# Merging the triangular-inverse stage into the chunk preparation generator and repacing the software pipeline

A Trainium2 kernel in Tile, reviewed for correctness before it was run.

## The reference

~~~python
import numpy as np
import jax
import jax.numpy as jnp
def _softmax(x, axis=-1):
    return jax.nn.softmax(x, axis=axis)
def _gelu(x):
    return jax.nn.gelu(x, approximate=True)
def _silu(x):
    return jax.nn.silu(x)
def _sigmoid(x):
    return jax.nn.sigmoid(x)
def _layernorm(x, axis=-1, eps=1e-05):
    m = jnp.mean(x, axis=axis, keepdims=True)
    v = jnp.var(x, axis=axis, keepdims=True)
    return (x - m) / jnp.sqrt(v + eps)
def _scatter_add(tgt, idx, src, axis=0):
    return tgt.at[idx].add(src)
def _segment_sum(src, seg, n):
    return jax.ops.segment_sum(src, seg, n)
kernel_name = 'mk_seq_postln_d1_jaxref_r2_3c4de4'
def setup_inputs(seed: int=0):
    np.random.seed(seed)
    _w = jnp.asarray
    def _L0_attn_setup():
        import jax, jax.numpy as jnp
        import numpy as np
        B, S, D_IN, D_H = (8, 1024, 512, 512)
        LR = 0.01
        key = jax.random.key(seed)
        ks = jax.random.split(key, 6)
        return {'in_seq': jax.random.normal(ks[0], (B, S, D_IN), jnp.float32), 'theta_K': jax.random.normal(ks[1], (D_H, D_IN), jnp.float32) * 0.02, 'theta_V': jax.random.normal(ks[2], (D_H, D_IN), jnp.float32) * 0.02, 'theta_Q': jax.random.normal(ks[3], (D_H, D_IN), jnp.float32) * 0.02, 'W0': jax.random.normal(ks[4], (D_H, D_H), jnp.float32) * 0.02, 'b0': jnp.zeros((D_H,), jnp.float32)}
    _L0_attn_in = _L0_attn_setup()
    def _L0_ffn_setup():
        import jax, jax.numpy as jnp
        import numpy as np
        E = 8
        K = 2
        key = jax.random.key(seed)
        ks = jax.random.split(key, 8)
        B, T, d = (4, 1024, 512)
        h = 4 * d // E
        s = 0.02
        X = jax.random.normal(ks[0], (B, T, d), jnp.float32)
        routing_W = jax.random.normal(ks[1], (E, d), jnp.float32) * s
        expert_bias = jnp.zeros((E,), jnp.float32)
        sW1 = jax.random.normal(ks[2], (d, h), jnp.float32) * s
        sb1 = jnp.zeros((h,), jnp.float32)
        sW2 = jax.random.normal(ks[3], (h, d), jnp.float32) * s
        sb2 = jnp.zeros((d,), jnp.float32)
        rW1 = jax.random.normal(ks[4], (E, d, h), jnp.float32) * s
        rb1 = jnp.zeros((E, h), jnp.float32)
        rW2 = jax.random.normal(ks[5], (E, h, d), jnp.float32) * s
        rb2 = jnp.zeros((E, d), jnp.float32)
        return dict(X=X, routing_W=routing_W, expert_bias=expert_bias, sW1=sW1, sb1=sb1, sW2=sW2, sb2=sb2, rW1=rW1, rb1=rb1, rW2=rW2, rb2=rb2)
    _L0_ffn_in = _L0_ffn_setup()
    _d = {'L0_attn_in_seq': _L0_attn_in['in_seq'], 'L0_attn_theta_K': _L0_attn_in['theta_K'], 'L0_attn_theta_V': _L0_attn_in['theta_V'], 'L0_attn_theta_Q': _L0_attn_in['theta_Q'], 'L0_attn_W0': _L0_attn_in['W0'], 'L0_attn_b0': _L0_attn_in['b0'], 'L0_ffn_routing_W': _L0_ffn_in['routing_W'], 'L0_ffn_expert_bias': _L0_ffn_in['expert_bias'], 'L0_ffn_sW1': _L0_ffn_in['sW1'], 'L0_ffn_sb1': _L0_ffn_in['sb1'], 'L0_ffn_sW2': _L0_ffn_in['sW2'], 'L0_ffn_sb2': _L0_ffn_in['sb2'], 'L0_ffn_rW1': _L0_ffn_in['rW1'], 'L0_ffn_rb1': _L0_ffn_in['rb1'], 'L0_ffn_rW2': _L0_ffn_in['rW2'], 'L0_ffn_rb2': _L0_ffn_in['rb2']}
    _x0 = _d['L0_attn_in_seq']
    _d['L0_attn_in_seq'] = jax.random.normal(jax.random.fold_in(jax.random.key(seed), 1), (2, 4096, 512), dtype=_x0.dtype)
    del _x0
    return _d
def reference(L0_attn_in_seq, L0_attn_theta_K, L0_attn_theta_V, L0_attn_theta_Q, L0_attn_W0, L0_attn_b0, L0_ffn_routing_W, L0_ffn_expert_bias, L0_ffn_sW1, L0_ffn_sb1, L0_ffn_sW2, L0_ffn_sb2, L0_ffn_rW1, L0_ffn_rb1, L0_ffn_rW2, L0_ffn_rb2):
    def _L0_attn_ref(in_seq, theta_K, theta_V, theta_Q, W0, b0):
        import jax, jax.numpy as jnp
        import numpy as np
        B, S, D_IN, D_H = (8, 1024, 512, 512)
        LR = 0.01
        d_h = W0.shape[0]
        K = jnp.einsum('bsd,ed->bse', in_seq, theta_K)
        V = jnp.einsum('bsd,ed->bse', in_seq, theta_V)
        Q = jnp.einsum('bsd,ed->bse', in_seq, theta_Q)
        def step(carry, kvq):
            W, b = carry
            k, v, q = kvq
            pred = W @ k + b
            g = 2.0 / d_h * (pred - v)
            W = W - LR * jnp.outer(g, k)
            b = b - LR * g
            out = W @ q + b
            return ((W, b), out)
        def run_seq(k_s, v_s, q_s):
            _, ys = jax.lax.scan(step, (W0, b0), (k_s, v_s, q_s))
            return ys
        return jax.vmap(run_seq)(K, V, Q)
    def _L0_ffn_ref(X, routing_W, expert_bias, sW1, sb1, sW2, sb2, rW1, rb1, rW2, rb2):
        import jax, jax.numpy as jnp
        import numpy as np
        E = 8
        K = 2
        B, T, d = X.shape
        shared = jax.nn.silu(X @ sW1 + sb1) @ sW2 + sb2
        logits = jnp.einsum('btd,ed->bte', X, routing_W) + expert_bias
        activation = jnp.sqrt(jax.nn.softplus(logits))
        top_vals, top_idx = jax.lax.top_k(activation, K)
        combine = jnp.sum(jax.nn.one_hot(top_idx, E, dtype=X.dtype) * top_vals[..., None], axis=-2)
        Xf = X.reshape(-1, d)
        cf = combine.reshape(-1, E)
        hdn = jax.nn.silu(jnp.einsum('nd,edh->enh', Xf, rW1) + rb1[:, None, :])
        y = jnp.einsum('enh,ehd->end', hdn, rW2) + rb2[:, None, :]
        routed = jnp.einsum('ne,end->nd', cf, y).reshape(B, T, d)
        return shared + routed
    x = L0_attn_in_seq
    x = _layernorm(x + _L0_attn_ref(x, L0_attn_theta_K, L0_attn_theta_V, L0_attn_theta_Q, L0_attn_W0, L0_attn_b0), axis=-1)
    x = _layernorm(x + _L0_ffn_ref(x, L0_ffn_routing_W, L0_ffn_expert_bias, L0_ffn_sW1, L0_ffn_sb1, L0_ffn_sW2, L0_ffn_sb2, L0_ffn_rW1, L0_ffn_rb1, L0_ffn_rW2, L0_ffn_rb2), axis=-1)
    return x
_drawn_inputs = setup_inputs
def setup_inputs(seed=0):
    import zlib
    import numpy as np
    out = dict(_drawn_inputs(seed))
    spreads = {'L0_attn_b0': (0.0, 0.1),
     'L0_ffn_expert_bias': (0.0, 0.1),
     'L0_ffn_sb1': (0.0, 0.506),
     'L0_ffn_sb2': (0.0, 0.1),
     'L0_ffn_rb1': (0.0, 0.324),
     'L0_ffn_rb2': (0.0, 0.1)}
    factors = {'L0_attn_theta_K': 3.154, 'L0_attn_theta_V': 3.217}
    for name, (base, spread) in spreads.items():
        noise = np.random.default_rng([zlib.crc32(name.encode()), seed]).standard_normal(out[name].shape)
        drawn = base * np.exp(spread * noise) if base else spread * noise
        out[name] = jnp.asarray(drawn.astype(out[name].dtype))
    for name, factor in factors.items():
        out[name] = (out[name] * factor).astype(out[name].dtype)
    return out
~~~

## The kernel before

This version passed the check below.

~~~python
from contextlib import ExitStack
import concourse.bass as bass
import concourse.tile as tile
from concourse import mybir
from concourse.masks import make_identity
from concourse._compat import with_exitstack
F32 = mybir.dt.float32
BF16 = mybir.dt.bfloat16
I32 = mybir.dt.int32
AF = mybir.ActivationFunctionType
ALU = mybir.AluOpType
AX = mybir.AxisListType
P = 128
LR = 0.01
EPS = 1e-5
SB = 32
HB = SB // 2
NB = P // SB
K = 2
GROUPS = (23, 8)
NW = 3
KQ_PACE, X_PACE, C_PACE = 1.0, 0.5, 5.0
PREP, INVERT = 12.0, 95.0
SKIP = 1 << 20
PSUM = bass.MemoryType.PSUM
def interleave(parts):
    live = [[0.0, total, gen] for total, gen in parts]
    while live:
        part = min(live, key=lambda p: p[0] / p[1])
        try:
            part[0] += next(part[2])
        except StopIteration:
            live.remove(part)
def part_of(gen, amount):
    done = 0.0
    while done < amount:
        try:
            n = next(gen)
        except StopIteration:
            return
        done += n
        yield n
def tile_order(n):
    starts = [0]
    for i in range(NW - 1):
        starts.append(starts[-1] + len(range(i, n, NW)))
    return [starts[k % NW] + k // NW for k in range(n)]
def held(gen, amount):
    yield amount
    yield from gen
@with_exitstack
def postln_block(ctx: ExitStack, tc: tile.TileContext, x, xT, thK, thV, thQ, w0, b0, masks, blk,
                 unit, order, rw, eb, w1s, b1s, w2s, b2s, b2e, wcat, out):
    nc = tc.nc
    B, S, D = x.shape
    NCH = S // P
    DC = D // P
    E = rw.shape[1]
    HF = w1s.shape[1]
    HC = HF // P
    T = B * P
    O2, OB1, OB2 = DC * HF, DC * HF + HC * D, DC * HF + HC * D + HC
    WROW = OB2 + D
    assert sum(GROUPS) == NCH - 1 and wcat.shape[1] == WROW
    BETA = 2.0 * LR / D
    const = ctx.enter_context(tc.tile_pool(name="const", bufs=1))
    xtp = ctx.enter_context(tc.tile_pool(name="xtp", bufs=2))
    xp = ctx.enter_context(tc.tile_pool(name="xp", bufs=3))
    kqp = ctx.enter_context(tc.tile_pool(name="kqp", bufs=2))
    prepp = ctx.enter_context(tc.tile_pool(name="prepp", bufs=2))
    stepp = ctx.enter_context(tc.tile_pool(name="stepp", bufs=2))
    ytp = ctx.enter_context(tc.tile_pool(name="ytp", bufs=1))
    hp = ctx.enter_context(tc.tile_pool(name="hp", bufs=1))
    gp = ctx.enter_context(tc.tile_pool(name="gp", bufs=2))
    cp = ctx.enter_context(tc.tile_pool(name="cp", bufs=2))
    plp = ctx.enter_context(tc.tile_pool(name="plp", bufs=1))
    sm = ctx.enter_context(tc.tile_pool(name="sm", bufs=2))
    invp = ctx.enter_context(tc.tile_pool(name="invp", bufs=1))
    dram = ctx.enter_context(tc.tile_pool(name="dram", bufs=2, space=bass.MemoryType.DRAM))
    ps_p = ctx.enter_context(tc.tile_pool(name="ps_p", bufs=2, space=PSUM))
    ps_s = ctx.enter_context(tc.tile_pool(name="ps_s", bufs=3, space=PSUM))
    ps_f = ctx.enter_context(tc.tile_pool(name="ps_f", bufs=3, space=PSUM))
    xT_t, x_t = {}, {}
    def load_xT(c):
        xT_t[c] = xtp.tile([P, DC, B, P], F32, tag="xT", name=f"xT_{c}")
        nc.sync.dma_start(out=xT_t[c], in_=xT[c])
    def load_x(c):
        x_t[c] = xp.tile([P, B, D], F32, tag="x", name=f"x_{c}")
        nc.sync.dma_start(out=x_t[c],
                          in_=x[:, c * P:(c + 1) * P, :].rearrange("s p d -> p s d"))
    load_xT(0)
    def weight(src, name):
        t = const.tile([P, DC, D], F32, tag=name, name=name)
        nc.sync.dma_start(out=t, in_=src.rearrange("(c p) e -> p c e", p=P))
        return t
    thK_sb = weight(thK, "thK")
    thQ_sb = weight(thQ, "thQ")
    ident = const.tile([P, P], F32, tag="ident", name="ident")
    make_identity(nc, ident)
    ones = const.tile([P, P], F32, tag="ones", name="ones")
    nc.gpsimd.memset(ones, 1.0)
    mask = const.tile([P, 2, P], F32, tag="mask", name="mask")
    nc.sync.dma_start(out=mask, in_=masks)
    blk_sb = const.tile([P, NB], F32, tag="blk", name="blk")
    nc.sync.dma_start(out=blk_sb, in_=blk)
    unit_sb = const.tile([P, 2, SB], F32, tag="unit", name="unit")
    nc.sync.dma_start(out=unit_sb, in_=unit)
    load_xT(1)
    nthV_sb = weight(thV, "thV")
    nc.scalar.mul(nthV_sb, nthV_sb, -1.0)
    W = []
    brep = []
    for s in range(B):
        W.append(weight(w0, f"W{s}"))
        bt = const.tile([P, D], F32, tag=f"brep{s}", name=f"brep{s}")
        nc.sync.dma_start(out=bt, in_=b0.partition_broadcast(P))
        brep.append(bt)
    load_x(0)
    load_x(1)
    rw_sb = const.tile([P, DC, E], F32, tag="rw", name="rw")
    nc.sync.dma_start(out=rw_sb, in_=rw.rearrange("(c p) e -> p c e", p=P))
    eb_sb = const.tile([P, E], F32, tag="eb", name="eb")
    nc.sync.dma_start(out=eb_sb, in_=eb.partition_broadcast(P))
    b1_sb = const.tile([P, HC], F32, tag="b1", name="b1")
    nc.sync.dma_start(out=b1_sb, in_=b1s)
    b2_sb = const.tile([P, D], F32, tag="b2", name="b2")
    nc.sync.dma_start(out=b2_sb, in_=b2s.partition_broadcast(P))
    b1e_sb = const.tile([P, E, HC], F32, tag="b1e", name="b1e")
    nc.sync.dma_start(out=b1e_sb, in_=wcat[:, OB1:OB2].rearrange("(e p) h -> p e h", p=P))
    w1_sb = const.tile([P, DC, HF], F32, tag="w1", name="w1")
    nc.sync.dma_start(out=w1_sb, in_=w1s.rearrange("(c p) h -> p c h", p=P))
    w2_sb = const.tile([P, HC, D], F32, tag="w2", name="w2")
    nc.sync.dma_start(out=w2_sb, in_=w2s.rearrange("(c p) d -> p c d", p=P))
    wbuf = []
    for i in range(NW):
        wbuf.append(const.tile([P, WROW], F32, tag=f"wb{i}", name=f"wb{i}"))
    lower = const.tile([P, E, E], F32, tag="lower", name="lower")
    nc.vector.memset(lower, 0.0)
    for e in range(1, E):
        nc.vector.memset(lower[:, e, 0:e], 1.0)
    def counted(name, n, step, base=0, per_partition=0):
        i = plp.tile([P, n], I32, tag="iota", name=f"i_{name}")
        nc.gpsimd.iota(i, pattern=[[step, n]], base=base, channel_multiplier=per_partition)
        t = const.tile([P, n], F32, tag=name, name=name)
        nc.vector.tensor_copy(t, i)
        return t
    NGM = max(GROUPS)
    NTM = K * B * NGM + E - 1
    row_p = counted("row_p", 1, 0, 0, 1)
    time_p = const.tile([P, len(GROUPS)], F32, tag="time_p", name="time_p")
    nc.sync.dma_start(out=time_p, in_=order[:, 0:P].rearrange("g p -> p g"))
    by_128 = counted("by_128", B * NGM, P)
    code = counted("code", B * NGM, P, 0, 1)
    kk = const.tile([P, K, E], F32, tag="kk", name="kk")
    for k in range(K):
        nc.vector.memset(kk[:, k, :], float(k))
    before = const.tile([P, P], BF16, tag="before", name="before")
    nc.vector.tensor_tensor(before, mask[:, 1, :], ident, ALU.subtract)
    ones16 = const.tile([P, P], BF16, tag="ones16", name="ones16")
    nc.vector.memset(ones16, 1.0)
    class Group:
        def __init__(self, g, c0, n):
            self.g, self.c0, self.n = g, c0, n
            self.rows = n * T
            self.cap = self.rows
            self.tiles = K * self.rows // P + E - 1
            self.order = tile_order(self.tiles)
        def begin(self):
            g = self.g
            def d(tag, shape):
                return dram.tile(shape, F32, tag=f"{tag}{g}", name=f"{tag}{g}", bufs=1)
            self.y, self.base = d("gy", [self.rows, D]), d("gb", [self.rows, D])
            self.tables = [d(f"gt{i}", [E * self.cap, 1]) for i in range(B * K)]
            self.ex = d("ge", [self.tiles * P, D])
            zero = plp.tile([P, E * self.cap // P], F32, tag="big", name=f"zero{g}")
            nc.vector.memset(zero, 0.0)
            for table in self.tables:
                nc.sync.dma_start(out=table.rearrange("(p n) o -> p (n o)", p=P), in_=zero)
            def t(tag, shape, dt=F32):
                return plp.tile(shape, dt, tag=f"{tag}{g}", name=f"{tag}{g}")
            i = plp.tile([P, E], I32, tag="iota", name=f"i_first{g}")
            nc.gpsimd.iota(i, pattern=[[self.cap, E]], base=0, channel_multiplier=0)
            self.first = t("first", [P, E])
            nc.vector.tensor_copy(self.first, i)
            self.next = t("next", [P, E])
            nc.vector.tensor_copy(self.next, self.first)
            self.cw = t("cw", [P, self.n, B, K])
            self.row = t("row", [P, self.n, B, K])
            self.widx = t("widx", [P, self.tiles], I32)
            self.gidx = t("gidx", [P, self.tiles], I32)
            self.sidx = t("sidx", [P, self.n, B, K], I32)
    groups, of_step = [], {}
    for g, n in enumerate(GROUPS):
        groups.append(Group(g, sum(GROUPS[:g]), n))
        for i in range(n):
            of_step[groups[g].c0 + i] = groups[g]
    def layernorm(t, tag, c, s, scalar=False):
        st = sm.tile([P, 6], F32, tag=tag + "st", name=f"{tag}st_{c}_{s}")
        nc.vector.bn_stats(st, t[:, s, :])
        mv = sm.tile([P, 2], F32, tag=tag + "mv", name=f"{tag}mv_{c}_{s}", bufs=3)
        nc.vector.bn_aggr(mv, st)
        rstd = sm.tile([P, 1], F32, tag=tag + "rs", name=f"{tag}rs_{c}_{s}", bufs=3)
        nc.vector.tensor_scalar(rstd, mv[:, 1:2], EPS, None, ALU.add)
        nc.scalar.activation(rstd, rstd, AF.Sqrt)
        yield
        nc.vector.reciprocal(rstd, rstd)
        if scalar:
            shift = sm.tile([P, 1], F32, tag=tag + "sh", name=f"{tag}sh_{c}_{s}")
            nc.vector.tensor_scalar(shift, mv[:, 0:1], rstd, -1.0, ALU.mult, ALU.mult)
            nc.scalar.activation(t[:, s, :], t[:, s, :], AF.Identity, bias=shift, scale=rstd)
        else:
            nc.vector.tensor_scalar(t[:, s, :], t[:, s, :], mv[:, 0:1], rstd,
                                    ALU.subtract, ALU.mult)
        yield
    prepared = {}
    def prep(c):
        xt = xT_t[c]
        KQ = kqp.tile([P, DC, B, 2, P], F32, tag="kq", name=f"kq_{c}")
        for j, th in enumerate((thK_sb, thQ_sb)):
            for ec in range(0, DC, 2):
                ps = ps_p.tile([P, 2, B, P], F32, tag="pp", name=f"pkq_{c}_{j}_{ec}")
                for i in range(2):
                    for dc in range(DC):
                        nc.tensor.matmul(
                            ps[:, i].rearrange("p s t -> p (s t)"),
                            th[:, dc, (ec + i) * P:(ec + i + 1) * P],
                            xt[:, dc].rearrange("p s t -> p (s t)"),
                            start=(dc == 0), stop=(dc == DC - 1))
                    yield KQ_PACE
                for i in range(2):
                    nc.scalar.copy(KQ[:, ec + i, :, j, :], ps[:, i])
        A1 = prepp.tile([P, B, P], F32, tag="A1", name=f"A1_{c}", bufs=1)
        AQ = prepp.tile([P, B, P], F32, tag="AQ", name=f"AQ_{c}")
        for s in range(B):
            ps = ps_p.tile([P, 2, P], F32, tag="pp", name=f"pa_{c}_{s}")
            for ec in range(DC):
                nc.tensor.matmul(ps.rearrange("p j t -> p (j t)"), KQ[:, ec, s, 0, :],
                                 KQ[:, ec, s].rearrange("p j t -> p (j t)"),
                                 start=(ec == 0), stop=(ec == DC - 1))
            nc.vector.tensor_scalar(A1[:, s, :], ps[:, 0, :], 1.0, -BETA, ALU.add, ALU.mult)
            nc.vector.scalar_tensor_tensor(AQ[:, s, :], ps[:, 1, :], 1.0, mask[:, 1, :],
                                           ALU.add, ALU.mult)
            yield KQ_PACE
        dL = dram.tile([NB, B, SB, SB], F32, tag="dL", name=f"dL_{c}")
        for q in range(NB):
            r = slice(q * SB, (q + 1) * SB)
            nc.sync.dma_start(out=dL[q].rearrange("s i j -> i s j"), in_=A1[r, :, r])
        M = A1
        nc.gpsimd.tensor_tensor(M, A1, mask[:, 0:1, :].broadcast_to([P, B, P]), ALU.mult)
        L = invp.tile([P, SB, SB], F32, tag="L", name=f"L_{c}")
        for q in range(NB):
            nc.sync.dma_start(
                out=L[q * SB:(q + 1) * SB].rearrange("p i j -> p (i j)"),
                in_=dL[q].rearrange("s i j -> s (i j)")[None].broadcast_to([HB, B, SB * SB]))
        X = invp.tile([P, 2, SB], F32, tag="X", name=f"X_{c}")
        nc.gpsimd.tensor_copy(X, unit_sb)
        prepared[c] = KQ, AQ, M, L, X
    def invert(c):
        M, L, X = prepared[c][2:]
        for j in range(SB - 1):
            for h in range(2):
                if j >= h * HB:
                    nc.vector.scalar_tensor_tensor(X[:, h, j + 1:], L[:, j + 1:, j],
                                                   X[:, h, j:j + 1], X[:, h, j + 1:],
                                                   ALU.mult, ALU.add)
            if j % 2 == 1 or j >= HB:
                yield X_PACE
        dX = dram.tile([NB, 2, HB * B, SB], F32, tag="dX", name=f"dX_{c}")
        for q in range(NB):
            nc.sync.dma_start(out=dX[q].rearrange("h p i -> p h i"), in_=X[q * SB:(q + 1) * SB])
        CT = invp.tile([P, B, SB], F32, tag="CT", name=f"CT_{c}")
        nc.sync.dma_start(out=CT, in_=dX.rearrange("q h (k s) i -> (q h k) s i", s=B))
        yield C_PACE
        C = invp.tile([P, B, SB], F32, tag="C", name=f"C_{c}")
        nc.vector.transpose(C.rearrange("p s j -> p (s j)"), CT.rearrange("p s j -> p (s j)"))
        DD = []
        for n, t in (("D", C), ("DT", CT)):
            d = prepp.tile([P, B, NB, SB], F32, tag=n, name=f"{n}_{c}", bufs=1)
            nc.vector.tensor_tensor(d, t[:, :, None, :].broadcast_to([P, B, NB, SB]),
                                    blk_sb[:, None, :, None].broadcast_to([P, B, NB, SB]),
                                    ALU.mult)
            DD.append(d.rearrange("p s q j -> p s (q j)"))
        prepared[c] = *prepared[c][:2], M, DD[0], DD[1]
        yield 1.0
    def join(c):
        M, D_, DT = prepared.pop(c)[2:]
        ps = ps_p.tile([P, B, P], F32, tag="pp", name=f"pn_{c}")
        for s in range(B):
            nc.tensor.matmul(ps[:, s, :], M[:, s, :], D_[:, s, :], start=True, stop=True)
        N = prepp.tile([P, B, P], F32, tag="N", name=f"N_{c}", bufs=1)
        nc.scalar.copy(N, ps)
        yield None
        Z = DT
        for l in range(1, NB):
            ps = ps_p.tile([P, B, P], F32, tag="pp", name=f"pz_{c}_{l}")
            for s in range(B):
                nc.tensor.matmul(ps[:, s, :], N[:, s, :], Z[:, s, :], start=True, stop=True)
            Z = prepp.tile([P, B, P], F32, tag="Z", name=f"Z_{c}_{l}", bufs=2)
            nc.vector.tensor_tensor(Z, ps, DT, ALU.add)
            yield Z
    normed = {}
    def step(c):
        KQ, AQ = prepared[c][:2]
        xt, xc = xT_t.pop(c), x_t.pop(c)
        y = xc
        R, F, K, norm = [], [], [], []
        for s in range(B):
            ps = ps_s.tile([P, D], F32, tag="ps", name=f"pr_{c}_{s}")
            for dc in range(DC):
                nc.tensor.matmul(ps, xt[:, dc, s, :], nthV_sb[:, dc, :],
                                 start=(dc == 0), stop=False)
                if dc % 2 == 1:
                    if s > 0:
                        Y = next(levels)
                    yield 2.0
            for ec in range(DC):
                nc.tensor.matmul(ps, KQ[:, ec, s, 0, :], W[s][:, ec, :],
                                 start=False, stop=(ec == DC - 1))
                if ec == 1:
                    if s > 0:
                        Y = next(levels)
                    yield 2.0
            r = stepp.tile([P, D], F32, tag="R", name=f"R_{c}_{s}")
            nc.vector.tensor_tensor(r, ps, brep[s], ALU.add)
            R.append(r)
            nc.gpsimd.tensor_tensor(xc[:, s, :], xc[:, s, :], brep[s], ALU.add)
            if s == 0:
                levels = join(c)
            else:
                Y = next(levels)
            yield 2.5
        for s in range(B):
            ps = ps_s.tile([P, DC, P], F32, tag="ps", name=f"pk_{c}_{s}")
            for ec in range(DC):
                nc.tensor.transpose(ps[:, ec, :], KQ[:, ec, s, 0, :], ident)
            k = stepp.tile([P, DC, P], F32, tag="K", name=f"K_{c}_{s}")
            nc.scalar.copy(k, ps)
            K.append(k)
        yield 2.0
        for s in range(B):
            ps = ps_s.tile([P, D], F32, tag="ps", name=f"pe_{c}_{s}")
            nc.tensor.matmul(ps, Y[:, s, :], R[s], start=True, stop=True)
            f = stepp.tile([P, D], F32, tag="F", name=f"F_{c}_{s}")
            nc.scalar.mul(f, ps, -BETA)
            F.append(f)
            yield 1.0
        for s in range(B):
            ps = ps_s.tile([P, D], F32, tag="ps", name=f"po_{c}_{s}")
            for ec in range(DC):
                nc.tensor.matmul(ps, KQ[:, ec, s, 1, :], W[s][:, ec, :],
                                 start=(ec == 0), stop=False)
                if ec == 1:
                    yield 2.0
            nc.tensor.matmul(ps, AQ[:, s, :], F[s], start=False, stop=True)
            nc.vector.tensor_tensor(y[:, s, :], ps, xc[:, s, :], ALU.add)
            yield 3.0
            for ec in range(DC):
                ps = ps_s.tile([P, D], F32, tag="ps", name=f"pw_{c}_{s}_{ec}")
                nc.tensor.matmul(ps, K[s][:, ec, :], F[s], start=True, stop=True)
                nc.vector.tensor_tensor(W[s][:, ec, :], ps, W[s][:, ec, :], ALU.add)
                yield 1.0
            ps = ps_s.tile([P, D], F32, tag="ps", name=f"pb_{c}_{s}")
            nc.tensor.matmul(ps, ones, F[s], start=True, stop=True)
            nc.vector.tensor_tensor(brep[s], ps, brep[s], ALU.add)
            yield 1.0
            norm.append(layernorm(y, "a", c, s))
            next(norm[s])
            if s == B - 1:
                next(norm[0])
            yield 0.1
        normed[c] = y, norm[B - 1]
    def router(c, yT):
        def small(tag, shape=(P, B, E), bufs=1):
            return sm.tile(list(shape), F32, tag=tag, name=f"{tag}_{c}", bufs=bufs)
        ps = ps_f.tile([P, B, E], F32, tag="pf", name=f"pl_{c}")
        for s in range(B):
            for dc in range(DC):
                nc.tensor.matmul(ps[:, s, :], yT[:, dc, s, :], rw_sb[:, dc, :],
                                 start=(dc == 0), stop=(dc == DC - 1))
        lg = small("lg")
        nc.vector.tensor_tensor(lg, ps, eb_sb[:, None, :].broadcast_to([P, B, E]), ALU.add)
        u = small("u")
        nc.vector.scalar_tensor_tensor(u, lg, -1.0, lg, ALU.mult, ALU.min)
        nc.scalar.activation(u, u, AF.Exp)
        yield
        w = small("w")
        nc.vector.tensor_scalar(w, u, 1.0, None, ALU.add)
        lnw = small("lnw")
        nc.scalar.activation(lnw, w, AF.Ln)
        rank = small("rank")
        full = [P, B, E, E]
        other = lg[:, :, None, :].broadcast_to(full)
        own = lg[:, :, :, None].broadcast_to(full)
        gt = small("gt", full)
        nc.vector.tensor_tensor(gt, other, own, ALU.is_gt)
        eq = small("eq", full)
        nc.vector.tensor_tensor(eq, other, own, ALU.is_equal)
        nc.vector.tensor_tensor(eq, eq, lower[:, None].broadcast_to(full), ALU.mult)
        nc.vector.tensor_tensor(gt, gt, eq, ALU.add)
        nc.vector.tensor_reduce(rank, gt, AX.X, ALU.add)
        yield
        wm = small("wm")
        nc.vector.tensor_scalar(wm, w, -1.0, None, ALU.add)
        z = small("z")
        nc.vector.tensor_scalar(z, wm, 0.0, None, ALU.is_equal)
        nc.vector.tensor_tensor(lnw, lnw, z, ALU.add)
        nc.vector.tensor_tensor(wm, wm, z, ALU.add)
        nc.vector.reciprocal(wm, wm)
        nc.vector.tensor_tensor(lnw, lnw, wm, ALU.mult)
        nc.vector.tensor_tensor(lnw, lnw, u, ALU.mult)
        act = small("act")
        nc.vector.scalar_tensor_tensor(act, lg, 0.0, lnw, ALU.max, ALU.add)
        nc.scalar.activation(act, act, AF.Sqrt)
        if c not in of_step:
            nc.vector.scalar_tensor_tensor(act, rank, K - 0.5, act, ALU.is_lt, ALU.mult)
            yield act
            return
        gr = of_step[c]
        j = c - gr.c0
        chosen = sm.tile([P, B, E], BF16, tag="chosen", name=f"chosen_{c}")
        nc.vector.tensor_scalar(chosen, rank, K - 0.5, None, ALU.is_lt)
        sel = small("sel", (P, B, K, E))
        full = [P, B, K, E]
        nc.vector.tensor_tensor(sel, rank[:, :, None, :].broadcast_to(full),
                                kk[:, None, :, :].broadcast_to(full), ALU.is_equal)
        yield
        ps = ps_f.tile([P, 2, B, E], F32, tag="pf", name=f"pq_{c}")
        for s in range(B):
            nc.tensor.matmul(ps[:, 0, s], before, chosen[:, s], start=True, stop=(s == 0))
            for r in range(s):
                nc.tensor.matmul(ps[:, 0, s], ones16, chosen[:, r], start=False,
                                 stop=(r == s - 1))
        for s in range(B):
            nc.tensor.matmul(ps[:, 1, 0], ones16, chosen[:, s], start=(s == 0),
                             stop=(s == B - 1))
        yield
        place = small("place")
        nc.vector.tensor_tensor(place, ps[:, 0],
                                gr.next[:, None, :].broadcast_to([P, B, E]), ALU.add)
        nc.vector.tensor_tensor(gr.next, ps[:, 1, 0], gr.next, ALU.add)
        for what, to in ((place, gr.row), (act, gr.cw)):
            v = small("selv", (P, B, K, E))
            nc.vector.tensor_tensor(v, sel, what[:, :, None, :].broadcast_to(full), ALU.mult)
            nc.vector.tensor_reduce(to[:, j], v, AX.X, ALU.add)
        ri = sm.tile([P, B, K], I32, tag="ri", name=f"ri_{c}")
        nc.vector.tensor_copy(ri, gr.row[:, j])
        for s in range(B):
            for k in range(K):
                nc.gpsimd.indirect_dma_start(
                    out=gr.tables[s * K + k],
                    out_offset=bass.IndirectOffsetOnAxis(ap=ri[:, s, k:k + 1], axis=0),
                    in_=code[:, j * B + s:j * B + s + 1], in_offset=None,
                    bounds_check=E * gr.cap - 1, oob_is_err=False)
    def shared(c):
        gr = of_step.get(c)
        if gr and c == gr.c0:
            gr.begin()
        y, norm = normed.pop(c)
        next(norm)
        yield 1.5
        yT = ytp.tile([P, DC, B, P], F32, tag="yT", name=f"yT_{c}")
        for dc in range(0, DC, 2):
            ps = ps_f.tile([P, 2, B, P], F32, tag="pf", name=f"pt_{c}_{dc}")
            for s in range(B):
                for i in range(2):
                    nc.tensor.transpose(ps[:, i, s, :], y[:, s, (dc + i) * P:(dc + i + 1) * P],
                                        ident)
            nc.scalar.copy(yT[:, dc:dc + 2].rearrange("p i s t -> p (i s t)"),
                           ps.rearrange("p i s t -> p (i s t)"))
        if gr:
            rows = slice((c - gr.c0) * T, (c - gr.c0 + 1) * T)
            nc.sync.dma_start(out=gr.y[rows].rearrange("(s p) d -> p s d", p=P), in_=y)
        yield 1.0
        routing = router(c, yT)
        next(routing)
        yield 1.5
        for s in range(B):
            nc.gpsimd.tensor_tensor(y[:, s, :], y[:, s, :], b2_sb, ALU.add)
        ps = ps_f.tile([P, HC, T], F32, tag="pf", name=f"ph_{c}")
        h = hp.tile([P, HC, B, P], F32, tag="h", name=f"h_{c}")
        for hc in range(HC):
            cf = next(routing)
            for dc in range(DC):
                nc.tensor.matmul(ps[:, hc, :], w1_sb[:, dc, hc * P:(hc + 1) * P],
                                 yT[:, dc].rearrange("p s t -> p (s t)"),
                                 start=(dc == 0), stop=(dc == DC - 1))
            nc.scalar.activation(h[:, hc].rearrange("p s t -> p (s t)"), ps[:, hc, :],
                                 AF.Silu, bias=b1_sb[:, hc:hc + 1])
            yield 2.0
        next(routing, None)
        yield 0.5
        if not gr:
            ps = ps_f.tile([E, B, P], F32, tag="pf", name=f"pct_{c}")
            for s in range(B):
                nc.tensor.transpose(ps[:, s, :], cf[:, s, :], ident)
            cfT = stepp.tile([E, B, P], F32, tag="K", name=f"cfT_{c}")
            nc.scalar.copy(cfT, ps)
            b2e_sb = stepp.tile([E, D], F32, tag="K", name="b2e")
            nc.sync.dma_start(out=b2e_sb, in_=b2e)
            yield 1.0
        for s in range(B):
            ps = ps_f.tile([P, D], F32, tag="pf", name=f"py_{c}_{s}")
            for hc in range(HC):
                nc.tensor.matmul(ps, h[:, hc, s, :], w2_sb[:, hc, :], start=(hc == 0),
                                 stop=(hc == HC - 1 and gr is not None))
            if not gr:
                nc.tensor.matmul(ps, cfT[:, s, :], b2e_sb, start=False, stop=True)
            nc.vector.tensor_tensor(y[:, s, :], ps, y[:, s, :], ALU.add)
            if s == B - 1:
                next(routing, None)
            yield 2.0
        if not gr:
            last.extend((y, yT, cf))
            return
        nc.sync.dma_start(out=gr.base[rows].rearrange("(s p) d -> p s d", p=P), in_=y)
        if c == gr.c0 + gr.n - 1:
            yield from plan(gr)
    last, dense_w = [], []
    def dense_weights(n):
        for _ in range(n):
            e = len(dense_w)
            if e < 2 + 1 + B:
                t = (thK_sb, thQ_sb, nthV_sb, *W)[e].rearrange("p c d -> p (c d)")
            elif e == E - 1:
                t = wbuf[0][:, 0:OB1]
            else:
                t = kqp.tile([P, DC * D], F32, tag="kq", name=f"wd_{e}")
            nc.sync.dma_start(out=t, in_=wcat[e * P:(e + 1) * P, 0:OB1])
            dense_w.append(t)
    def dense(c):
        y, yT, cf = last
        h_e = {}
        for e in range(E + 1):
            if e < E:
                w = dense_w[e]
                h_e[e] = stepp.tile([P, HC, T], F32, tag="F", name=f"hd_{e}")
                for hc in range(HC):
                    ps = ps_f.tile([P, T], F32, tag="pf", name=f"pd_{e}_{hc}")
                    for dc in range(DC):
                        nc.tensor.matmul(ps, w[:, dc * HF + hc * P:dc * HF + (hc + 1) * P],
                                         yT[:, dc].rearrange("p s t -> p (s t)"),
                                         start=(dc == 0), stop=(dc == DC - 1))
                    nc.scalar.activation(h_e[e][:, hc, :], ps, AF.Silu,
                                         bias=b1e_sb[:, e, hc:hc + 1])
                    yield 2.0
            if e > 0:
                w, h = dense_w[e - 1], h_e.pop(e - 1)
                for s in range(B):
                    ps = ps_s.tile([P, D], F32, tag="ps", name=f"pyd_{e}_{s}")
                    for hc in range(HC):
                        nc.tensor.matmul(ps, h[:, hc, s * P:(s + 1) * P],
                                         w[:, O2 + hc * D:O2 + (hc + 1) * D],
                                         start=(hc == 0), stop=(hc == HC - 1))
                    nc.vector.scalar_tensor_tensor(y[:, s, :], ps, cf[:, s, e - 1:e], y[:, s, :],
                                                   ALU.mult, ALU.add)
                    if e == E:
                        for _ in layernorm(y, "d", c, s, scalar=True):
                            pass
                        nc.sync.dma_start(out=out[s, c * P:(c + 1) * P, :], in_=y[:, s, :])
                    yield 2.0
    def plan(gr):
        NT, CAP, g = gr.tiles, gr.cap, gr.g
        def tmp(tag, shape, name=None, dt=F32):
            return plp.tile(shape, dt, tag=tag, name=f"{name or tag}_{g}")
        by_time = tmp("has", [P, NT], "by_time")
        nc.sync.dma_start(out=by_time, in_=order[g, 0:NT].partition_broadcast(P))
        count = tmp("count", [P, E])
        nc.vector.tensor_tensor(count, gr.next, gr.first, ALU.subtract)
        full = [P, E, CAP // P]
        more = tmp("big", full, "more")
        nc.vector.tensor_tensor(more, by_128[:, None, 0:CAP // P].broadcast_to(full),
                                count[:, :, None].broadcast_to(full), ALU.is_lt)
        tiles = tmp("tiles", [P, E])
        nc.vector.tensor_reduce(tiles, more, AX.X, ALU.add)
        low = tmp("low", [P, E, E])
        nc.vector.tensor_tensor(low, lower, tiles[:, None, :].broadcast_to([P, E, E]), ALU.mult)
        upto = tmp("upto", [P, E])
        nc.vector.tensor_reduce(upto, low, AX.X, ALU.add)
        nc.vector.tensor_tensor(upto, upto, tiles, ALU.add)
        past = tmp("past", [P, E])
        nc.vector.tensor_scalar(past, upto, time_p[:, g:g + 1], None, ALU.is_le)
        r = tmp("r", [P, 2])
        nc.vector.tensor_reduce(r[:, 0:1], past, AX.X, ALU.add)
        nc.vector.tensor_tensor(past, past, tiles, ALU.mult)
        nc.vector.tensor_reduce(r[:, 1:2], past, AX.X, ALU.add)
        nc.vector.scalar_tensor_tensor(r[:, 0:1], r[:, 0:1], float(CAP // P), time_p[:, g:g + 1],
                                       ALU.mult, ALU.add)
        nc.vector.tensor_tensor(r[:, 0:1], r[:, 0:1], r[:, 1:2], ALU.subtract)
        nc.vector.tensor_scalar(r[:, 0:1], r[:, 0:1], float(E * CAP // P - 1), None, ALU.min)
        r32 = tmp("r32", [P, 1], dt=I32)
        nc.vector.tensor_copy(r32, r[:, 0:1])
        yield 0.2
        wr = tmp("wr", [P, NT])
        half = (NT + 1) // 2
        for i in range(0, NT, half):
            r = slice(i, min(i + half, NT))
            full = [P, r.stop - r.start, E]
            over = tmp("big", full, f"over{i}")
            nc.vector.tensor_tensor(over, by_time[:, r, None].broadcast_to(full),
                                    upto[:, None, :].broadcast_to(full), ALU.is_ge)
            nc.vector.tensor_reduce(wr[:, r], over, AX.X, ALU.add)
        nc.vector.tensor_scalar(wr, wr, float(E - 1), float(P), ALU.min, ALU.mult)
        nc.vector.tensor_scalar(wr, wr, row_p, None, ALU.add)
        has = tmp("has", [P, NT - NW])
        nc.vector.tensor_tensor(has, wr[:, NW:], wr[:, :NT - NW], ALU.is_equal)
        nc.vector.tensor_copy(gr.widx[:, 0:NW], wr[:, 0:NW])
        nc.vector.scalar_tensor_tensor(gr.widx[:, NW:], has, float(SKIP), wr[:, NW:],
                                       ALU.mult, ALU.add)
        step = tmp("step", [P, E - 1])
        nc.vector.tensor_scalar(step, tiles[:, 0:E - 1], float(P), float(-CAP),
                                ALU.mult, ALU.add)
        n = gr.n * B * K
        full = [P, n, E - 1]
        rows = gr.row.rearrange("p n s k -> p (n s k)")
        adj = tmp("big", full, "adj")
        nc.vector.tensor_tensor(adj, rows[:, :, None].broadcast_to(full),
                                gr.first[:, None, 1:].broadcast_to(full), ALU.is_ge)
        nc.vector.tensor_tensor(adj, adj, step[:, None, :].broadcast_to(full), ALU.mult)
        sl = tmp("sl", [P, n])
        nc.vector.tensor_reduce(sl, adj, AX.X, ALU.add)
        nc.vector.tensor_tensor(gr.sidx.rearrange("p n s k -> p (n s k)"), sl, rows, ALU.add)
        codes = tmp("big", [NT, B * K, P], "codes")
        for i, table in enumerate(gr.tables):
            nc.gpsimd.indirect_dma_start(
                out=codes[:, i, :], out_offset=None, in_=table.rearrange("(r n) o -> r (n o)", n=P),
                in_offset=bass.IndirectOffsetOnAxis(ap=r32[0:NT, 0:1], axis=0),
                bounds_check=E * CAP // P - 1, oob_is_err=False)
        yield 8.0
        ps = ps_f.tile([P, NT], F32, tag="pf", name=f"pc_{g}")
        for i in range(B * K):
            nc.tensor.matmul(ps, codes[:, i, :], ident[0:NT, 0:NT], start=(i == 0),
                             stop=(i == B * K - 1))
        nc.vector.tensor_copy(gr.gidx, ps)
        yield 0.2
    def routed(gr):
        NT = gr.tiles
        g_t, gT, h_t = {}, {}, {}
        def tokens(k):
            g_t[k] = gp.tile([P, D], F32, tag="g", name=f"g_{gr.g}_{k}", bufs=3)
            nc.gpsimd.indirect_dma_start(
                out=g_t[k], out_offset=None, in_=gr.y,
                in_offset=bass.IndirectOffsetOnAxis(ap=gr.gidx[:, k:k + 1], axis=0),
                bounds_check=gr.rows - 1, oob_is_err=False)
        def weights(k):
            nc.gpsimd.indirect_dma_start(
                out=wbuf[k % NW], out_offset=None, in_=wcat,
                in_offset=bass.IndirectOffsetOnAxis(ap=gr.widx[:, k:k + 1], axis=0),
                bounds_check=E * P - 1, oob_is_err=False)
        def turn(k):
            ps = ps_f.tile([P, DC, P], F32, tag="pf", name=f"pg_{gr.g}_{k}")
            t = g_t.pop(k)
            for dc in range(DC):
                nc.tensor.transpose(ps[:, dc, :], t[:, dc * P:(dc + 1) * P], ident)
            gT[k] = gp.tile([P, DC, P], F32, tag="gT", name=f"gT_{gr.g}_{k}", bufs=1)
            nc.scalar.copy(gT[k], ps)
        def hidden(k):
            w, t = wbuf[k % NW], gT.pop(k)
            ps = ps_f.tile([P, HC, P], F32, tag="pf", name=f"phe_{gr.g}_{k}")
            for hc in range(HC):
                for dc in range(DC):
                    nc.tensor.matmul(ps[:, hc, :], w[:, dc * HF + hc * P:dc * HF + (hc + 1) * P],
                                     t[:, dc, :], start=(dc == 0), stop=(dc == DC - 1))
            h_t[k] = gp.tile([P, HC, P], F32, tag="he", name=f"he_{gr.g}_{k}")
            for hc in range(HC):
                nc.scalar.activation(h_t[k][:, hc, :], ps[:, hc, :], AF.Silu,
                                     bias=w[:, OB1 + hc:OB1 + hc + 1])
        def second(k):
            w, h = wbuf[k % NW], h_t.pop(k)
            ps = ps_f.tile([P, D], F32, tag="pf", name=f"pye_{gr.g}_{k}")
            for hc in range(HC):
                nc.tensor.matmul(ps, h[:, hc, :], w[:, O2 + hc * D:O2 + (hc + 1) * D],
                                 start=(hc == 0), stop=(hc == HC - 1))
            o = gp.tile([P, D], F32, tag="o", name=f"o_{gr.g}_{k}")
            nc.vector.tensor_tensor(o, ps, w[:, OB2:OB2 + D], ALU.add)
            v = gr.order[k]
            nc.sync.dma_start(out=gr.ex[v * P:(v + 1) * P], in_=o)
        for k in range(NW):
            tokens(k)
            weights(k)
        yield 4.5
        turn(0)
        yield 0.5
        for k in range(NT):
            if k + NW < NT:
                tokens(k + NW)
            hidden(k)
            if k + 1 < NT:
                turn(k + 1)
            yield 2.5
            second(k)
            if k + NW < NT:
                weights(k + NW)
            yield 2.0
    def collect(gr):
        got = {}
        def fetch(j):
            c = gr.c0 + j
            acc = cp.tile([P, B, D], F32, tag="acc", name=f"acc_{c}", bufs=3)
            nc.gpsimd.dma_start(out=acc,
                                in_=gr.base[j * T:(j + 1) * T].rearrange("(s p) d -> p s d", p=P))
            z = []
            for s in range(B):
                for k in range(K):
                    t = cp.tile([P, D], F32, tag=f"z{s}{k}", name=f"z_{c}_{s}_{k}")
                    nc.gpsimd.indirect_dma_start(
                        out=t, out_offset=None, in_=gr.ex,
                        in_offset=bass.IndirectOffsetOnAxis(ap=gr.sidx[:, j, s, k:k + 1], axis=0),
                        bounds_check=gr.tiles * P - 1, oob_is_err=False)
                    z.append(t)
            got[j] = acc, z
        fetch(0)
        yield 2.0
        for j in range(gr.n):
            c = gr.c0 + j
            if j + 1 < gr.n:
                fetch(j + 1)
            acc, z = got.pop(j)
            norm = []
            for s in range(B):
                for k in range(K):
                    nc.vector.scalar_tensor_tensor(acc[:, s, :], z[s * K + k],
                                                   gr.cw[:, j, s, k:k + 1], acc[:, s, :],
                                                   ALU.mult, ALU.add)
                    yield 0.8
                norm.append(layernorm(acc, "f", c, s, scalar=True))
                next(norm[s])
                yield 0.4
                if s > 0:
                    next(norm[s - 1])
            next(norm[B - 1])
            nc.scalar.dma_start(out=out[:, c * P:(c + 1) * P, :].rearrange("s p d -> p s d"),
                                in_=acc)
    TILE, COLLECT, SHARED, PLAN, DENSE = 4.5, 4.0, 15.0, 10.0, 64.0
    a, b = groups
    tiles = [routed(gr) for gr in groups]
    collects = [collect(gr) for gr in groups]
    spread = range(b.c0 + 1, NCH - 4)
    COLLECTED = {NCH - 4: 5, NCH - 3: 5, NCH - 2: 5, NCH - 1: 3}
    ahead = prep(1)
    ctx.enter_context(tc.manual_schedule(engines={mybir.EngineType.PE, mybir.EngineType.DVE}))
    interleave([(PREP, prep(0))])
    interleave([(INVERT, invert(0)), (7 * KQ_PACE, part_of(ahead, 7 * KQ_PACE))])
    for c in range(NCH):
        parts = [(43.0, step(c))]
        if c + 1 < NCH:
            parts.append((PREP - 7 * KQ_PACE, ahead) if c == 0 else (PREP, prep(c + 1)))
        if c > 0:
            parts.append((INVERT, invert(c)))
        if c > 0:
            amount = SHARED + (PLAN if c in (b.c0, NCH - 1) else 0.0)
            parts.append((amount * (2 if c == NCH - 1 else 1), shared(c - 1)))
        if c in spread:
            amount = (a.tiles + 3) * TILE / len(spread)
            parts.append((amount, part_of(tiles[0], amount)))
        if c > spread[-1]:
            amount = COLLECTED[c] * COLLECT
            parts.append((1.5 * amount, held(part_of(collects[0], amount), 0.25 * amount)))
        interleave(parts)
        if c + 2 < NCH:
            load_xT(c + 2)
            load_x(c + 2)
        if c == NCH - 2:
            dense_weights(2)
    dense_weights(1 + B + 2)
    next(tiles[1])
    interleave([(b.tiles * TILE, tiles[1]), (60.0, shared(NCH - 1)),
                ((a.n - sum(COLLECTED.values())) * COLLECT, collects[0])])
    dense_weights(E - len(dense_w))
    interleave([(DENSE, dense(NCH - 1)), (b.n * COLLECT, collects[1])])
def _masks(np):
    i, j = np.arange(P)[:, None], np.arange(P)[None, :]
    mask = np.stack([i // SB < j // SB, i <= j], 1)
    blk = i // SB == np.arange(NB)[None, :]
    k = np.arange(P)[:, None, None] % SB // 2
    unit = np.arange(SB)[None, None, :] == np.array([0, HB])[None, :, None] + k
    return mask.astype(np.float32), blk.astype(np.float32), unit.astype(np.float32)
def kernel(**inputs):
    import numpy as np
    import concourse.bacc as bacc
    from concourse.bass_utils import run_bass_kernel_spmd
    a = {k.removeprefix("L0_"): np.asarray(v) for k, v in inputs.items()}
    x = a["attn_in_seq"]
    B, S, D = x.shape
    H = a["ffn_sW1"].shape[1]
    E = a["ffn_rW1"].shape[0]
    def rows(w):
        return w.reshape(E, w.shape[1] // P, P, w.shape[2]).transpose(0, 2, 1, 3).reshape(E, P, -1)
    wcat = np.concatenate(
        [rows(a["ffn_rW1"]), rows(a["ffn_rW2"]),
         a["ffn_rb1"].reshape(E, H // P, P).transpose(0, 2, 1),
         np.broadcast_to(a["ffn_rb2"][:, None, :], (E, P, D))], 2).reshape(E * P, -1)
    mask, blk, unit = _masks(np)
    tiles = [K * n * B + E - 1 for n in GROUPS]
    order = np.array([tile_order(n) + [0] * (max(max(tiles), P) - n) for n in tiles], np.float32)
    arrays = {
        "x": x,
        "xT": x.reshape(B, S // P, P, D // P, P).transpose(1, 4, 3, 0, 2),
        "thK": a["attn_theta_K"].T,
        "thV": a["attn_theta_V"].T,
        "thQ": a["attn_theta_Q"].T,
        "w0": a["attn_W0"].T,
        "b0": a["attn_b0"],
        "masks": mask,
        "blk": blk,
        "unit": unit,
        "order": order,
        "rw": a["ffn_routing_W"].T,
        "eb": a["ffn_expert_bias"],
        "w1": a["ffn_sW1"],
        "b1": a["ffn_sb1"].reshape(H // P, P).T,
        "w2": a["ffn_sW2"],
        "b2": a["ffn_sb2"],
        "b2e": a["ffn_rb2"],
        "wcat": wcat,
    }
    arrays = {f"{k}_in": np.ascontiguousarray(v) for k, v in arrays.items()}
    nc = bacc.Bacc("TRN2", target_bir_lowering=False, num_devices=1)
    args = [nc.dram_tensor(k, v.shape, mybir.dt.from_np(v.dtype), kind="ExternalInput").ap()
            for k, v in arrays.items()]
    out = nc.dram_tensor("y_out", x.shape, F32, kind="ExternalOutput").ap()
    with tile.TileContext(nc) as tc:
        postln_block(tc, *args, out)
    r = run_bass_kernel_spmd(nc, [arrays], core_ids=[0])
    return r.results[0]["y_out"]
~~~

## The change

The change folds `invert` into `prep`, so that one generator builds K, Q, the Gram blocks and the finished block inverses for a chunk. All of that work now runs one chunk ahead of `step(c)`, which should find `D` and `DT` ready instead of sharing its own interval with the inversion. New pace constants spread the longer generator over the 43 units of a step. At start-up, `prep(0)` is interleaved with the eight projection slices of `prep(1)`.

~~~diff
--- before.py
+++ after.py
@@ -18,10 +18,10 @@
 NB = P // SB
 K = 2
 GROUPS = (23, 8)
 NW = 3
-KQ_PACE, X_PACE, C_PACE = 1.0, 0.5, 5.0
-PREP, INVERT = 12.0, 95.0
+KQ_PACE, L_PACE, X_PACE, C_PACE = 5.5, 13.0, 0.9, 7.0
+PREP = 108.0
 SKIP = 1 << 20
 PSUM = bass.MemoryType.PSUM
 def interleave(parts):
     live = [[0.0, total, gen] for total, gen in parts]
@@ -253,11 +253,9 @@
                 out=L[q * SB:(q + 1) * SB].rearrange("p i j -> p (i j)"),
                 in_=dL[q].rearrange("s i j -> s (i j)")[None].broadcast_to([HB, B, SB * SB]))
         X = invp.tile([P, 2, SB], F32, tag="X", name=f"X_{c}")
         nc.gpsimd.tensor_copy(X, unit_sb)
-        prepared[c] = KQ, AQ, M, L, X
-    def invert(c):
-        M, L, X = prepared[c][2:]
+        yield L_PACE
         for j in range(SB - 1):
             for h in range(2):
                 if j >= h * HB:
                     nc.vector.scalar_tensor_tensor(X[:, h, j + 1:], L[:, j + 1:, j],
@@ -279,9 +277,9 @@
             nc.vector.tensor_tensor(d, t[:, :, None, :].broadcast_to([P, B, NB, SB]),
                                     blk_sb[:, None, :, None].broadcast_to([P, B, NB, SB]),
                                     ALU.mult)
             DD.append(d.rearrange("p s q j -> p s (q j)"))
-        prepared[c] = *prepared[c][:2], M, DD[0], DD[1]
+        prepared[c] = KQ, AQ, M, DD[0], DD[1]
         yield 1.0
     def join(c):
         M, D_, DT = prepared.pop(c)[2:]
         ps = ps_p.tile([P, B, P], F32, tag="pp", name=f"pn_{c}")
@@ -737,16 +735,13 @@
     spread = range(b.c0 + 1, NCH - 4)
     COLLECTED = {NCH - 4: 5, NCH - 3: 5, NCH - 2: 5, NCH - 1: 3}
     ahead = prep(1)
     ctx.enter_context(tc.manual_schedule(engines={mybir.EngineType.PE, mybir.EngineType.DVE}))
-    interleave([(PREP, prep(0))])
-    interleave([(INVERT, invert(0)), (7 * KQ_PACE, part_of(ahead, 7 * KQ_PACE))])
+    interleave([(PREP, prep(0)), (PREP, part_of(ahead, 8 * KQ_PACE))])
     for c in range(NCH):
         parts = [(43.0, step(c))]
         if c + 1 < NCH:
-            parts.append((PREP - 7 * KQ_PACE, ahead) if c == 0 else (PREP, prep(c + 1)))
-        if c > 0:
-            parts.append((INVERT, invert(c)))
+            parts.append((PREP - 8 * KQ_PACE, ahead) if c == 0 else (PREP, prep(c + 1)))
         if c > 0:
             amount = SHARED + (PLAN if c in (b.c0, NCH - 1) else 0.0)
             parts.append((amount * (2 if c == NCH - 1 else 1), shared(c - 1)))
         if c in spread:
~~~

## The check

The check is the build for the chip, then a run in the instruction-level simulator with its race detector on. The run must end, and the outputs must be finite and agree with the reference within bounds. The ways it can end:

A. it passes
B. a data race: two accesses to the same memory (SBUF, PSUM or DRAM) that nothing orders, a PSUM bank conflict among them
C. a semaphore race: a wait that different increments can meet, or an increment or clear that is not ordered with a wait and can change what the wait sees
D. deadlock or hang: instructions wait on each other for ever, whether the build finds the cycle, the simulator stops, or the run times out
E. NaN or inf turns up in an output or on the way
F. wrong values: finite, but they differ from the reference by more than the check allows
G. a read of memory that was never written or still holds another tile's data, or an access out of bounds
H. the build refuses the kernel: no space, an operand or instruction that the hardware rules do not allow, or a check of the builder such as low-precision accumulation
I. the chip stops the program with an error

## The review, before the run

**Data handed over.** `prepared[c] = KQ, AQ, M, DD[0], DD[1]` still has five entries. `interleave` exhausts `prep(c+1)` before iteration c+1, so `step` and `join` find finished entries. The numerics are unchanged.

**Amounts.** `prep` has eight projection yields (2 j × 2 ec × 2 i), two Gram yields, one L yield, 23 X yields, then C and 1.0. That is 55 + 13 + 20.7 + 7 + 1 = 96.7 against `PREP` = 108.

**Steady state, c ≥ 1.**
- `A1` has `bufs=1`, and `M = A1` is read by `join(c)`. `prep(c+1)` first writes `A1` when it stands at 44/108 = 0.407, so `step(c)` must have reached at least 17.5 of 43.
- The `join(c)` calls run while `step` stands at 8.5, 10.5, 12.5 and 14.5, so all are issued by 17.0. The single-buffered `A1`, `D`, `DT`, `N`, `L`, `X`, `C` and `CT` are therefore reused after their last readers. Safe.
- `KQ` and `AQ` have two slots for chunks c and c+1. Safe.
- In `ps_p`, an open projection tile holds one slot while `join` cycles through the other. Safe.

**Late reuse.** `dense_weights(2)` overwrites `thK_sb` and `thQ_sb` after iteration NCH-2, when the last `prep` has ended. Safe.

**Start-up.** `part_of(ahead, 8 * KQ_PACE)` stops after exactly 44.0, the eighth projection yield. `pkq_1_1_2` may keep one `pp` slot, because its copies are not yet issued. `prep(0)` can finish its Gram tiles in the other slot. Safe up to here.

**Iteration c = 0** deserves the least trust. The parts are `step(0)` over 43 and `ahead` over 108 − 44 = 64.
1. `step(0)` goes first on the tie and reaches 2/43 = 0.047.
2. `ahead` at 0 resumes. It copies `pkq_1_1_2`, computes `pa_1_0`, and issues `nc.vector.tensor_scalar(A1[:, s, :], ...)`, the first write of `A1_1`. It reaches 5.5/64 = 0.086.
3. `step(0)` reaches 4/43 = 0.093.
4. `ahead` issues `pa_1_1` and its DVE reads, reaching 11/64 = 0.172.
5. `step(0)` reaches 6, then 8.5 (0.198). Only now does it create `levels = join(0)`.
6. `ahead` issues the `dL` and `L` transfers and reaches 24/64 = 0.375.
7. `step(0)` calls `next(levels)`, which issues `pn_0`, the matmul that reads `M_0`, which is `A1_0`.

`A1` has one slot. `A1_1` cannot take it until `A1_0` is released, and that release waits for the `pn_0` matmuls. `tc.manual_schedule` names PE and DVE, so DVE is stuck at the `A1_1` write, and every later DVE instruction waits behind it.

`pn_0` cannot run either. It needs a `pp` slot, and `ps_p` has `bufs=2`. One is held by `pa_1_0` and the other by `pa_1_1`. Both are released only after their DVE reads, which include the blocked write. So `A1_1` waits for `pn_0`, `pn_0` waits for a `pp` slot, and that slot waits for `A1_1`.

Reordering would not help, because tiles of one tag are first written in code order. A `pp` tile is 2·2·128·4 = 2048 bytes, one bank. The pools use 2 + 3 + 3 banks, all eight that the Trainium skill's "PSUM — Partial Sum Buffer" gives, so no spare slot exists.

The old code stopped `ahead` one projection slice earlier. That slice brought it to 1/5 = 0.2, and `step(0)` had to pass 8.5/43 = 0.198 into `join(0)` before `A1_1` was written. The new prologue lost that guard.

**Races and uninitialised reads.** Tile generates the waits, and `X` is filled from `unit_sb` before the recursion. Nothing new is exposed.

Chances: A 5%, B 1%, C 0.5%, D 90%, E 0.5%, F 1%, G 0.5%, H 1%, I 0.5%.

Forecast: D

## The result

The version deadlocked.

~~~text
DeadlockException: Deadlock detected!
Tile i_first1_9275 (needed by I-9276, InstIota from kernel.py::182) is waiting for a slot of tag 'iota' of pool 'plp' (bufs=1); all of that tag's slots are held by i_first0_608.
Tile xT_2_582 (needed by I-583, InstDMACopy from kernel.py::86) is waiting for a slot of tag 'xT' of pool 'xtp' (bufs=2); all of that tag's slots are held by xT_0_105, xT_1_124.
Tile x_3_981 (needed by I-982, InstDMACopy from kernel.py::89) is waiting for a slot of tag 'x' of pool 'xp' (bufs=3); all of that tag's slots are held by x_0_137, x_1_139, x_2_584.
Tile X_2_823 (needed by I-824, InstTensorCopy from kernel.py::256) is waiting for a slot of tag 'X' of pool 'invp' (bufs=1); all of that tag's slots are held by X_1_407.
Tile pn_0_412 (needed by I-413, InstMatmult from kernel.py::287) is waiting for a slot of tag 'pp' of pool 'ps_p' (bufs=2); all of that tag's slots are held by pa_1_0_373, pa_1_1_382.
Tile A1_1_371 (needed by I-378, InstTensorScalarPtr from kernel.py::240) is waiting for a slot of tag 'A1' of pool 'prepp' (bufs=1); all of that tag's slots are held by A1_0_278.
If the tiles on a line above must be live at the same time, raise bufs= for their tag or give some of them another tag.
  line 816, in kernel: with tile.TileContext(nc) as tc:
~~~

## The repair

A later version passed the same check. Against the failing version:

~~~diff
--- before.py
+++ after.py
@@ -740,7 +740,7 @@
     for c in range(NCH):
         parts = [(43.0, step(c))]
         if c + 1 < NCH:
-            parts.append((PREP - 8 * KQ_PACE, ahead) if c == 0 else (PREP, prep(c + 1)))
+            parts.append((PREP - 8 * KQ_PACE + 30.0, held(ahead, 30.0)) if c == 0 else (PREP, prep(c + 1)))
         if c > 0:
             amount = SHARED + (PLAN if c in (b.c0, NCH - 1) else 0.0)
             parts.append((amount * (2 if c == NCH - 1 else 1), shared(c - 1)))
~~~

## Why

**The lines.** `A1` is allocated with `bufs=1`, and `M = A1` keeps that tile alive until `join(c)` multiplies by `M[:, s, :]` into `pn_{c}`. The `pn_0` matmuls are therefore the last readers of `A1_0`. The first write of `A1_1` is the `nc.vector.tensor_scalar(A1[:, s, :], ...)` that follows the `pa_1_0` matmuls. `tc.manual_schedule` covers PE and DVE, so both run in code order.

**Code order in iteration c = 0.** The change stops the prologue with `part_of(ahead, 8 * KQ_PACE)`, after all eight projection slices. It then gives `ahead` a total of 108 − 44 = 64 against 43 for `step(0)`.

- `step(0)` reaches 2/43 = 0.047.
- `ahead`, still at 0, emits `pa_1_0` and the write of `A1_1`, and reaches 0.086.
- `step(0)` reaches 0.093. `ahead` emits `pa_1_1` and reaches 0.172.
- `step(0)` reaches 0.140 and then 0.198, where it creates `levels`.
- `ahead` emits the `dL`, `M`, `L` and `X` work and reaches 0.375.
- `step(0)` calls `next(levels)`, which emits `pn_0`.

The tool's numbers agree with this order. Tile `pa_1_0` is 373, its four matmuls fill 374 to 377, and the write of `A1_1` is I-378. Two `step(0)` matmuls fill 380 and 381 before `pa_1_1` at 382. `X_1` is 407 and `pn_0` is 412.

**The cycle.** `A1_0` (278) is the holder, and the write of `A1_1` (I-378) is the earlier waiter. DVE stops there until `pn_0`, which comes later in code (I-413), has read `A1_0`. `pn_0` needs a `pp` slot, and both slots belong to `pa_1_0_373` and `pa_1_1_382`. Those are freed only by DVE reads at or behind I-378. Hence `A1_1` waits for `pn_0`, `pn_0` waits for a `pp` slot, and the slot waits for DVE.

The other four lines of the message (`iota`, `xT`, `x`, `X`) name tiles that come later in code. Their slots wait on PE or DVE work behind the block, so they are consequences.

**Why the earlier version built.** It stopped `ahead` after seven slices. The eighth took `ahead` to 1/5 = 0.2, just above 8.5/43 = 0.198, so `step(0)` emitted `pn_0` before `A1_1` was written.

**The repair.** `held(ahead, 30.0)` makes the first turn of `ahead` a pure delay, with a total of 64 + 30 = 94. `ahead` goes to 30/94 = 0.319 without emitting anything. `step(0)` then runs through 4, 6, 8.5, 10.5, 12.5 and 14.5 (0.337) before `ahead` resumes. `pn_0` is emitted on the way to 10.5, so the last reader of `A1_0` precedes the write of `A1_1`. During the delay `pn_0`, `pz_0_1` and `pz_0_2` are emitted; `pz_0_3` is emitted after the delay, behind `pa_1_0`.

This removes the cycle rather than hiding it, and the repaired version passed. The order still hangs on pace constants, as it did before. In steady state `pn_c` is emitted when `step(c)` goes on from 8.5/43 = 0.198, and the next `A1` is first written when `prep(c+1)` goes on from 44/108 = 0.407, so the margin there is much wider than the earlier version's 0.198 against 0.2. The repair is one line, so no part of it is unrelated.

**Not settled.** Giving `A1` two slots should also break the cycle, but it was not run, and SBUF space for it is not shown. A third `pp` slot is not available, since the pools already use 2 + 3 + 3 banks. Whether folding `invert` into `prep` gained any time is not shown.

## On a chip

The build stopped with `DeadlockException`, so no program reached a chip. The fault is more than a checker's objection: if the same waits were issued, PE and DVE would wait on each other for ever, and the Trainium skill's "Debugging Trainium Hangs" lists an unsatisfiable set of dependencies as a cause of kernel hangs. That this kernel would hang on a chip was not run.

## The review in hindsight

The review was right. The deciding step was to run `interleave` by hand for c = 0, where `ahead` starts at zero progress with its projections already spent, instead of resting on the steady-state result. Point 2, "issues `nc.vector.tensor_scalar(A1[:, s, :], ...)`, the first write of `A1_1`", set against point 7, "calls `next(levels)`, which issues `pn_0`", fixed the code order, and the tile numbers in the message follow that order.

It also did not stop at `A1`. A blocked DVE alone would have been freed by `pn_0`, since PE has its own order. Counting the two `pp` slots, held by `pa_1_0` and `pa_1_1`, closed the cycle, and the tool names the same two holders. Comparing with the earlier 0.2 against 0.198 explained why the previous version had built.

## What to carry to other kernels

When generators are interleaved by progress ratios, pace constants and start-up offsets decide program order, so a change of numbers alone can create a deadlock. For each tag with `bufs=1`, check that the previous tile's last reader is emitted before the next tile's first write, and check the first trip separately from the steady state. Then see whether that reader itself needs a slot held by work queued behind the blocked write. Where the margin is a few thousandths of a ratio, hold the later generator back explicitly, as the repair did.
